# A change to a kernel

A Trainium2 kernel in Tile. Each change is traced through the code before it is run; then its result is given, and at the end why.

## The inputs

The reference program's inputs, by name, type and shape:

~~~text
x: float32 [8, 256, 128]
ctx_512: float32 [8, 1601, 64]
L0_xattn_Wq: float32 [128, 128]
L0_xattn_bq: float32 [128]
L0_xattn_Wk: float32 [64, 128]
L0_xattn_bk: float32 [128]
L0_xattn_Wv: float32 [64, 128]
L0_xattn_bv: float32 [128]
L0_xattn_Wo: float32 [128, 128]
L0_xattn_bo: float32 [128]
L0_ffn_gamma1: float32 [128]
L0_ffn_Wq: float32 [128, 128]
L0_ffn_bq: float32 [128]
L0_ffn_Wdown: float32 [128, 64]
L0_ffn_bdown: float32 [64]
L0_ffn_Wup: float32 [64, 256]
L0_ffn_bup: float32 [256]
L0_ffn_Wo: float32 [128, 128]
L0_ffn_bo: float32 [128]
L0_ffn_gamma2: float32 [128]
L0_ffn_Wg: float32 [128, 8]
L0_ffn_bg: float32 [8]
L0_ffn_We: float32 [8, 128, 128]
L1_xattn_Wq: float32 [128, 1024]
L1_xattn_Wk: float32 [64, 1024]
L1_xattn_Wv: float32 [64, 1024]
L1_xattn_Wo: float32 [1024, 128]
L1_xattn_bo: float32 [128]
L1_ffn_w1: float32 [512, 128]
L1_ffn_conv_w: float32 [512, 1, 3]
L1_ffn_conv_b: float32 [512]
L1_ffn_w2: float32 [128, 512]
L2_xattn_Wq: float32 [128, 128]
L2_xattn_bq: float32 [128]
L2_xattn_Wk: float32 [64, 128]
L2_xattn_bk: float32 [128]
L2_xattn_Wv: float32 [64, 128]
L2_xattn_bv: float32 [128]
L2_ffn_macro_w: float32 [128, 4]
L2_ffn_micro_w: float32 [4, 128, 2]
L2_ffn_gate_w: float32 [8, 128, 256]
L2_ffn_up_w: float32 [8, 128, 256]
L2_ffn_down_w: float32 [8, 256, 128]
L3_xattn_Wq: float32 [128, 128]
L3_xattn_Wkv: float32 [256, 64]
L3_xattn_Wo: float32 [128, 128]
L3_ffn_gate_w: float32 [32, 128]
L3_ffn_gate_bias: float32 [32]
L3_ffn_w_gate: float32 [32, 64, 128]
L3_ffn_w_up: float32 [32, 64, 128]
L3_ffn_w_down: float32 [32, 128, 64]
L3_ffn_sh_gate: float32 [128, 128]
L3_ffn_sh_up: float32 [128, 128]
L3_ffn_sh_down: float32 [128, 128]
~~~

## The kernel

This version passes the check below. Parts that the changes do not touch are left out, as marked.

~~~python
from contextlib import ExitStack, contextmanager
import concourse.bass as bass
import concourse.tile as tile
from concourse import mybir
from concourse.masks import make_identity
from concourse._compat import with_exitstack
F32 = mybir.dt.float32
F32R = mybir.dt.float32r
AF = mybir.ActivationFunctionType
ALU = mybir.AluOpType
AX = mybir.AxisListType
P = 128
D = 128
DC = 64
NB = 8
LQ = 256
QT = LQ // P
LK = 1601
NC = (LK + P - 1) // P
LAST = LK - (NC - 1) * P
MAGIC = 12582912.0
# ... lines 22 to 27 stand in the diff
    PS = bass.MemoryType.PSUM
    const = ctx.enter_context(tc.tile_pool(name="const", bufs=1))
    dram = ctx.enter_context(tc.tile_pool(name="dram", bufs=1, space=bass.MemoryType.DRAM))
    ctd = [dram.tile([P, KW], F32, tag=f"ctd{b}", name=f"ctd{b}") for b in range(NB)]
    w3d = [dram.tile([P, 16, P], F32, tag=f"w3d{i}", name=f"w3d{i}") for i in range(3)]
    sel3d = dram.tile([DC, 16, P], F32, tag="sel3d", name="sel3d")
    ps = {}
    big = {}
    @contextmanager
    def psum(**bufs):
        with ExitStack() as es:
            for n, k in bufs.items():
                ps[n] = es.enter_context(tc.tile_pool(name=f"ps_{n}", bufs=k, space=PS))
            yield
            ps.clear()
    def pm():
        return ps["m"].tile([P, 512], F32, tag="m", name="pm")
# ... lines 45 to 58 left out
    def load(name, shape, src, **kw):
        t = const.tile(shape, F32, tag=name, name=name)
# ... lines 61 to 91 left out
    w0q = load("L0_xattn_Wq", [P, D], a["L0_xattn_Wq"])
    w0o = load("L0_xattn_Wo", [P, D], a["L0_xattn_Wo"])
    b0q = column("L0_xattn_bq", D)
    b0k = column("L0_xattn_bk", D)
    b0v = column("L0_xattn_bv", D)
    X = []
    for b in range(NB):
        x = const.tile([P, QT, D], F32, tag=f"x{b}", name=f"x{b}")
        dma(out=x, in_=a["x"][b].rearrange("(j p) d -> p j d", p=P))
        X.append(x)
    b0o = rows("L0_xattn_bo", D)
# ... lines 103 to 116 left out
    def bigtile(name, dt=F32, tag="big", bufs=3):
        return big["pool"].tile([P, 16, P], dt, tag=tag, name=name, bufs=bufs)
# ... lines 119 to 164 left out
        pt = pm()
# ... lines 166 to 168 left out
        pt = pm()
# ... lines 170 to 177 left out
    def layernorm(pool, b):
# ... lines 179 to 182 left out
        for j in range(QT):
            nc.vector.bn_stats(st[:, j, :], X[b][:, j, :])
        for j in range(QT):
            nc.vector.bn_aggr(mv[:, j, :], st[:, j, :])
        nc.scalar.activation(rs, mv[:, :, 1], AF.Sqrt, bias=eps_ln, scale=1.0)
        nc.vector.reciprocal(rs, rs)
        for j in range(QT):
            nc.vector.tensor_scalar(y[:, j, :], X[b][:, j, :], mv[:, j, 0:1], rs[:, j:j + 1],
                                    ALU.subtract, ALU.mult)
        return y
    def layernorm_all(pool, bs=range(NB)):
# ... lines 194 to 197 left out
        for i, b in enumerate(bs):
            for j in range(QT):
                nc.vector.bn_stats(st[:, i, j, :], X[b][:, j, :])
# ... lines 201 to 203 left out
        nc.scalar.activation(rs, mv[:, :, :, 1], AF.Sqrt, bias=eps_ln, scale=1.0)
        nc.vector.reciprocal(rs, rs)
        return mv[:, :, :, 0], rs
    def normalise(pool, b, mean, rs):
        y = pool.tile([P, QT, D], F32, tag="ln_y", name="ln_y")
        for j in range(QT):
            nc.vector.tensor_scalar(y[:, j, :], X[b][:, j, :], mean[:, j:j + 1], rs[:, j:j + 1],
# ... lines 211 to 215 left out
    def guess(pool, x, name):
        r = pool.tile([P, x.shape[-1]], F32, tag=name, name=name)
# ... lines 218 to 221 left out
    def refine(pool, r, x, name, eng=nc.gpsimd):
        t = pool.tile([P, x.shape[-1]], F32, tag=name, name=name)
        for _ in range(3):
# ... lines 225 to 228 left out
    def moments(pool, b):
# ... lines 230 to 232 left out
        for j in range(QT):
            nc.vector.bn_stats(st[:, j, :], X[b][:, j, :])
# ... lines 235 to 243 left out
    EARLY, LATE = ("pe", "act0", "dve"), ("act", "pool")
    def run(steps, names):
        for name in names:
            for step in steps:
                if name in step:
                    step[name]()
# ... lines 250 to 252 left out
    def split_biased(hi, lo, src, bias):
        nc.scalar.activation(hi, src, AF.Identity, bias=bias, scale=1.0)
        nc.vector.scalar_tensor_tensor(lo, src, bias, hi.bitcast(F32), ALU.add, ALU.subtract)
    def wide(n_heads, make_maps, bo, before=None, extra=None):
        with ExitStack() as es:
            one = es.enter_context(tc.tile_pool(name="wi1", bufs=1))
            two = es.enter_context(tc.tile_pool(name="wi2", bufs=2))
            es.enter_context(psum(s=4, t=2, o=1, m=1))
            es.enter_context(tc.manual_schedule())
            A = one.tile([P, n_heads, 2, DC], F32, name="A")
            B = one.tile([P, n_heads, D], F32, name="B")
            ct, v, y, yT, q, own = {}, {}, {}, {}, {}, {}
            def load_batch(b):
                ct[b] = two.tile([P, KW], F32R, tag="ct", name="ct")
                nc.sync.dma_start(out=ct[b].bitcast(F32), in_=ctd[b])
                v[b] = two.tile([P, NC, DC], F32, tag="v", name="v")
                load_context(v[b], b)
            load_batch(0)
            steps = {}
            if before is not None:
# ... lines 273 to 291 stand in the diff
                    run(more_steps[n], EARLY + LATE)
            stats = {}
            def measure(b):
                stats[b] = deviation(two, b)
            def start_batch(b):
                y[b] = normalise(two, b, *stats[b])
                if bo is not None:
                    nc.gpsimd.tensor_tensor(X[b], X[b], bo[:, None, :].to_broadcast([P, QT, D]), ALU.add)
            def turn_y(b):
                yT[b] = flip_tokens(two, y[b], "yT")
            def query(b, h):
                pt = pm()
                nc.tensor.matmul(pt[:, 0:LQ], lhsT=A[:, h, :, :].rearrange("p s c -> p (s c)"), rhs=yT[b],
                                 start=True, stop=True)
                hi, lo = q[b, h] = [two.tile([P, LQ], F32R, tag=n, name=n) for n in ("qh", "ql")]
                src = pt[:, 0:LQ]
                if bias is None:
                    return (lambda: nc.scalar.copy(hi, src),
                            lambda: nc.vector.tensor_tensor(lo, src, hi.bitcast(F32), ALU.subtract))
                qb, kb, kb0 = bias
# ... lines 312 to 314 left out
                def low():
                    nc.vector.scalar_tensor_tensor(lo, src, qb, hi.bitcast(F32), ALU.add, ALU.subtract)
                    own[b] = two.tile([P, QT], F32, tag="own", name="own")
                    nc.vector.tensor_scalar(own[b], pt[:, LQ:LQ + QT], kb0, None, ALU.add)
                return lambda: nc.scalar.activation(hi, src, AF.Identity, bias=qb, scale=1.0), low
# ... lines 320 to 323 left out
            def scores(n, c):
                b, h, j = jobs[n]
                st[n, c] = ps["s"].tile([P, 512], F32, tag="s", name="st")
                at, w = 512 * c, min(512, KW - 512 * c)
                for i in range(2):
                    nc.tensor.matmul(st[n, c][:, 0:w], lhsT=q[b, h][i][:, j * P:(j + 1) * P],
                                     rhs=ct[b][:, at:at + w], start=(i == 0), stop=(i == 1))
            def maximum(n, c):
                if c == 0:
                    ls[n] = two.tile([P, 12], F32, tag="ls", name="ls", bufs=3)
                nc.vector.tensor_reduce(ls[n][:, c:c + 1], st[n, c][:, 0:BANK[c][1]], AX.X, ALU.max)
                if c == 3:
                    shift = ls[n][:, 4:5]
                    nc.vector.tensor_reduce(shift, ls[n][:, 0:4], AX.X, ALU.max, negate=True)
                    if bias is not None:
                        b, _, j = jobs[n]
# ... lines 340 to 342 left out
            def exponentials(n):
                e[n] = two.tile([P, LK], F32, tag="e", name="e")
                for c, (at, w) in enumerate(BANK):
                    nc.scalar.activation(e[n][:, at:at + w], st[n, c][:, 0:w], AF.Exp, bias=ls[n][:, 4:5], scale=1.0,
                                         accum_out=ls[n][:, 5 + c:6 + c])
            turned = {}
            def turn(n, i):
                t = ps["t"].tile([P, 512], F32, tag="t", name="t")
                p = turned[n, i] = two.tile([P, 512], F32, tag="pt", name="pt", bufs=5)
                cs = range(4 * i, min(4 * i + 4, NC))
                m = P if cs[-1] < NC - 1 else LAST
# ... lines 354 to 358 left out
            def values(n, cs):
# ... lines 360 to 362 left out
                for c in cs:
                    m = P if c < NC - 1 else LAST
                    half = slice(DC * (c % 2), DC * (c % 2) + DC)
                    nc.tensor.matmul(o[n][half, 0:P], lhsT=v[b][0:m, c, :],
                                     rhs=turned[n, c // 4][0:m, (c % 4) * P:(c % 4 + 1) * P],
                                     start=(c < 2), stop=(c >= NC - 2))
            def sums(n):
                nc.vector.tensor_reduce(ls[n][:, 9:10], ls[n][:, 5:9], AX.X, ALU.add)
                nc.vector.reciprocal(ls[n][:, 9:10], ls[n][:, 9:10])
            def take(n):
                tail[n] = two.tile([P, P], F32, tag="os", name="os")
# ... lines 374 to 377 left out
            def add(n):
                b, h, j = jobs[n]
                nc.vector.scalar_tensor_tensor(X[b][:, j, :], o[n][:, P:P + D], ls[n][:, 9:10], X[b][:, j, :],
                                               ALU.mult, ALU.add)
            last = len(jobs) - 1
            loads, measures, starts, beside = {}, {}, {}, {}
            for b in range(NB):
                first = b * per_b
# ... lines 386 to 394 left out
            for n in sorted({*loads, *measures, *starts}):
                if n < 0:
# ... lines 397 to 400 left out
                    for b in starts.get(n, []):
# ... lines 402 to 409 left out
            for n, (b, h, j) in enumerate(jobs):
                more = n < last
                for k in loads.get(n, []):
# ... lines 413 to 422 left out
                for k in measures.get(n, []):
                    measure(k)
                for k in starts.get(n, []):
# ... lines 426 to 435 left out
                run(beside.get(n, []), EARLY)
                values(n, range(NC))
                take(n)
                run(beside.get(n, []), LATE)
            project(last)
            add(last)
    def fold(two, A, B, h0, wqT, wkT, wvT, wo, mask, scale):
        hb = mask.shape[1]
        mk = two.tile([P, hb, DC], F32, tag="mk", name="mk")
        nc.vector.tensor_tensor(mk, wkT[:, None, :].to_broadcast([P, hb, DC]),
                                mask[:, :, None].to_broadcast([P, hb, DC]), ALU.mult)
        pt = pm()
        pv = pt[:, 0:hb * DC].rearrange("p (h c) -> p h c", c=DC)
        nc.tensor.matmul(pt[:, 0:hb * DC], lhsT=wqT, rhs=mk.rearrange("p h c -> p (h c)"), start=True, stop=True)
        for s in range(2):
            nc.vector.tensor_scalar(A[:, h0:h0 + hb, s, :], pv, scale, None, ALU.mult)
        mv = two.tile([P, hb, 2, DC], F32, tag="mv", name="mv")
        for s in range(2):
            nc.vector.tensor_tensor(mv[:, :, s, :], wvT[:, None, :].to_broadcast([P, hb, DC]),
                                    mask[:, :, None].to_broadcast([P, hb, DC]), ALU.mult)
        pt = po()
        for h in range(hb):
            nc.tensor.matmul(pt[:, h * D:(h + 1) * D], lhsT=mv[:, h, :, :].rearrange("p s c -> p (s c)"), rhs=wo,
                             start=True, stop=True)
        nc.vector.tensor_copy(B[:, h0:h0 + hb, :], pt[:, 0:hb * D].rearrange("p (h f) -> p h f", f=D))
    def maps1(one, two, A, B):
        def part(k):
            qk1, ov1 = big["1"]
            wqT = two.tile([P, P], F32, tag="wqT", name="wqT")
            wkT = two.tile([P, DC], F32, tag="wkT", name="wkT")
            wvT = two.tile([P, DC], F32, tag="wvT", name="wvT")
            pt = ps["t"].tile([P, 512], F32, tag="t", name="t")
            nc.tensor.transpose(pt[:, 0:P], qk1[:, k, :], ident)
            nc.tensor.transpose(pt[:, P:P + DC], qk1[0:DC, 8 + k, :], ident[0:DC, 0:DC])
            nc.tensor.transpose(pt[:, P + DC:2 * P], ov1[0:DC, 8 + k, :], ident[0:DC, 0:DC])
            nc.scalar.copy(wqT, pt[:, 0:P])
            nc.scalar.copy(wkT, pt[:, P:P + DC])
            nc.scalar.copy(wvT, pt[:, P + DC:2 * P])
            fold(two, A, B, 2 * k, wqT, wkT, wvT, ov1[:, k, :], heads2, 64 ** -0.5)
        return [lambda k=k: part(k) for k in range(8)]
    def maps2(one, two, A, B):
        def whole():
            wqT, wkT = (two.tile([P, P], F32, tag=n, name=n) for n in ("wqT", "wkT"))
            flip(wqT, w2q)
            for s in range(2):
                flip(wkT[:, s * DC:(s + 1) * DC], w2k)
            pt = pm()
            nc.tensor.matmul(pt[:, 0:P], lhsT=wqT, rhs=wkT, start=True, stop=True)
            nc.vector.tensor_copy(A.rearrange("p h s c -> p (h s c)"), pt[:, 0:P])
            nc.vector.tensor_copy(B[:, 0, :], w2v)
            bqs = two.tile([P, P], F32, name="bqs")
            nc.vector.tensor_scalar(bqs, ones, b2q, None, ALU.mult)
            out = one.tile([P, 3], F32, name="biases")
            pt = pm()
            for i, (m, x) in enumerate(((wkT, b2q), (wqT, b2k), (bqs, b2k))):
                nc.tensor.matmul(pt[:, i:i + 1], lhsT=m, rhs=x, start=True, stop=True)
# ... lines 492 to 498 stand in the diff
            two = es.enter_context(tc.tile_pool(name="na2", bufs=2))
            es.enter_context(psum(m=3, s=4, o=1))
            es.enter_context(tc.manual_schedule())
            def bank():
                return ps["s"].tile([P, 512], F32, tag="s", name="st")
            PIECES = [(at, min(512, LK - at)) for at in range(0, LK, 512)]
            K = [[one.tile([P, KW], F32R, tag=f"K{i}{t}", name=f"K{i}{t}") for t in range(2)] for i in range(RING)]
            Q = [[one.tile([P, LQ], F32R, tag=f"Q{i}{t}", name=f"Q{i}{t}") for t in range(2)] for i in range(RING)]
            V = [one.tile([P, NC * 2 * D + 32], F32, tag=f"V{i}", name=f"V{i}") for i in range(2)]
            M = [one.tile([P, QT, 32], F32R, tag=f"M{i}", name=f"M{i}") for i in range(2)]
            y, yT, ct, raw, khl, qhl, od, sums, rs, ot, stats = ({} for _ in range(11))
            def load_raw(b):
                if first:
                    raw[b] = two.tile([P, NC, DC], F32, tag="raw", name="raw", bufs=1)
                    load_context(raw[b], b)
            def load_ct(b):
                ct[b] = one.tile([P, KW], F32R, name="ct")
                if not first:
                    nc.sync.dma_start(out=ct[b].bitcast(F32), in_=ctd[b])
            load_raw(0)
            load_ct(0)
            wk, wv = one.tile([P, P], F32, name="wk2"), one.tile([P, P], F32, name="wv2")
            wkT(bank, wk)
            wvT(bank, wv)
# ... lines 523 to 525 left out
            s0 = layernorm_all(one, [0])
            wkh, wkl, wvh, wvl = (one.tile([P, P], F32R, name=n) for n in ("wkh", "wkl", "wvh", "wvl"))
# ... lines 528 to 530 left out
            zero = one.tile([16, LQ], F32R, name="zero")
# ... lines 532 to 535 left out
            if bq is not None:
                bqs = one.tile([P, 1], F32, name="bqs")
                nc.vector.tensor_scalar(bqs, bq, scale, None, ALU.mult)
            def make_ct(b, ahead=False):
                nat = {}
                def cut(at, w):
                    c0, c1 = at // P, -(-(at + w) // P)
                    n = nat[at] = two.tile([P, 4, 2, DC], F32R, tag="nat", name="nat")
                    m = P if c1 < NC else LAST
                    dst, src = n[0:m, 0:c1 - c0, :, :], raw[b][0:m, c0:c1, :]
# ... lines 546 to 551 left out
                def turn(at, w):
                    pt = bank()
                    c0 = at // P
                    for c in range(c0, -(-(at + w) // P)):
                        m = P if c < NC - 1 else LAST
                        nc.tensor.transpose(pt[:, c * P - at:c * P - at + m],
                                            nat[at][0:m, c - c0, :, :].rearrange("p s d -> p (s d)").bitcast(F32),
                                            ident[0:m, 0:m])
                    nc.scalar.copy(ct[b][:, at:at + w], pt[:, 0:w])
                    if at + w == LK:
                        nc.scalar.copy(ct[b][:, LK:KW], pt[:, w - 1:w])
                        nc.sync.dma_start(out=ctd[b], in_=ct[b].bitcast(F32))
                return ([lambda at=at, w=w: cut(at, w) for at, w in PIECES],
                        [lambda at=at, w=w: turn(at, w) for at, w in PIECES])
            def make_k(b, ahead=False):
                kh, kl = khl[b] = [one.tile([P, KW], F32R, name=n) for n in ("kh", "kl")]
                def part(at, w):
                    pt = bank()
                    for i, u in enumerate((wkh, wkl)):
                        nc.tensor.matmul(pt[:, 0:w], lhsT=u, rhs=ct[b][:, at:at + w], start=(i == 0), stop=(i == 1))
                    hi, lo = kh[:, at:at + w], kl[:, at:at + w]
                    if ahead:
                        if bk is None:
                            split(hi, lo, pt[:, 0:w])
                        else:
                            split_biased(hi, lo, pt[:, 0:w], bk)
                        return
                    k = two.tile([P, 512], F32, tag="k", name="k")
                    if bk is None:
                        nc.scalar.copy(k[:, 0:w], pt[:, 0:w])
                    else:
                        nc.scalar.activation(k[:, 0:w], pt[:, 0:w], AF.Identity, bias=bk, scale=1.0)
                    nc.gpsimd.tensor_copy(hi, k[:, 0:w])
                    nc.gpsimd.tensor_tensor(lo, k[:, 0:w], hi.bitcast(F32), ALU.subtract)
                return [lambda at=at, w=min(512, KW - at): part(at, w) for at, _ in PIECES]
            def make_y(b, ahead=False):
                mean, rstd = stats[b]
                y[b] = two.tile([P, QT, D], F32, tag="ln_y", name="ln_y")
                for j in range(QT):
                    (nc.vector if ahead else nc.gpsimd).tensor_scalar(
                        y[b][:, j, :], X[b][:, j, :], mean[:, j:j + 1], rstd[:, j:j + 1], ALU.subtract, ALU.mult)
            def add_bias(b):
                if bo is not None:
                    nc.gpsimd.tensor_tensor(X[b], X[b], bout[:, None, :].to_broadcast([P, QT, D]), ALU.add)
            def turn_y(b):
                pt = bank()
                for j in range(QT):
                    nc.tensor.transpose(pt[:, j * P:(j + 1) * P], y[b][:, j, :], ident)
                yT[b] = one.tile([P, LQ], F32, name="yT")
                nc.scalar.copy(yT[b], pt[:, 0:LQ])
            def make_q(b, ahead=False):
                pt = bank()
                nc.tensor.matmul(pt[:, 0:LQ], lhsT=wq, rhs=yT[b], start=True, stop=True)
                q = one.tile([P, LQ], F32, name="q")
                if bqs is None:
                    nc.scalar.activation(q, pt[:, 0:LQ], AF.Copy, scale=scale)
                else:
                    nc.scalar.activation(q, pt[:, 0:LQ], AF.Identity, bias=bqs, scale=scale)
                hi, lo = qhl[b] = [two.tile([P, LQ], F32R, tag=n, name=n) for n in ("qh", "ql")]
# ... lines 611 to 615 left out
            def make_v(b):
                def part(at, w):
                    pt = bank()
                    c0, c1 = at // P, -(-(at + w) // P)
                    m = P if c1 < NC else LAST
                    for c in range(c0, c1):
                        for i, u in enumerate((wvh, wvl)):
                            nc.tensor.matmul(pt[0:m, (c - c0) * P:(c - c0 + 1) * P],
                                             lhsT=ct[b][:, c * P:c * P + m], rhs=u,
                                             start=(i == 0), stop=(i == 1))
                    nc.scalar.copy(V[b % 2][0:m, 2 * D * c0:2 * D * c1:2], pt[0:m, 0:(c1 - c0) * P])
                return [lambda at=at, w=w: part(at, w) for at, w in PIECES]
# ... lines 628 to 637 left out
            def maxima(n):
                mx = two.tile([P, QT, 4, 4], F32, tag="mx", name="mx", bufs=3)
                last = KW - 1536
                def pair(t, js, at, w):
                    k, q = K[n % RING][t], Q[n % RING][t]
                    pt = [pm() for g in range(2)]
                    for x, j in enumerate(js):
# ... lines 645 to 648 left out
                    for g in range(2):
                        nc.vector.tensor_reduce(mx[:, js[0]:js[-1] + 1, 2 * t + g, at // 512],
                                                pt[g][:, 0:len(js) * w].rearrange("p (j k) -> p j k", k=w),
                                                AX.X, ALU.max)
                def shift():
                    m = two.tile([P, QT, 4], F32, tag="mxn", name="mxn")
                    nc.vector.tensor_reduce(m, mx, AX.X, ALU.max, negate=True)
# ... lines 656 to 661 left out
            def place_shift(n):
                pt = bank()
                for j in range(QT):
                    nc.tensor.transpose(pt[0:32, j * P:(j + 1) * P], M[n % 2][:, j, :].bitcast(F32), ident)
                st = two.tile([32, LQ], F32, tag="st32", name="st32")
# ... lines 667 to 669 left out
            def finish(b):
                def invert(x):
                    if x == 0:
                        rs[b] = one.tile([P, LQ], F32, name="rs")
                        ot[b] = one.tile([P, LQ], F32, name="ot")
                    at = slice(x * P, (x + 1) * P)
                    nc.vector.reciprocal(rs[b][:, at], sums[b][:, at])
                    nc.gpsimd.tensor_tensor(ot[b][:, at], od[b][:, at], rs[b][:, at], ALU.mult)
                def project():
                    pt = bank()
                    for j in range(QT):
                        nc.tensor.matmul(pt[:, j * D:(j + 1) * D], lhsT=ot[b][:, j * P:(j + 1) * P], rhs=wo,
# ... lines 682 to 687 stand in the diff
            turn_y(0)
            make_q(0, True)
            if first:
                for f, g in zip(*make_ct(0, True)):
                    f()
                    g()
            for f in make_k(0, True):
# ... lines 695 to 706 left out
            rest = layernorm_all(one, range(1, NB))
            for b in range(1, NB):
                stats[b] = tuple(x[:, b - 1, :] for x in rest)
            if bo is not None:
                bvr, bout = one.tile([P, P], F32, name="bvr"), one.tile([P, D], F32, name="bout")
                nc.vector.tensor_scalar(bvr, ones, bv, None, ALU.mult)
                pt = bank()
# ... lines 714 to 732 stand in the diff
                    g()
                load_raw(2)
            nc.gpsimd.memset(V[1], 1.0)
            before = []
            steps = (NC + 1) // 2
            more = maxima(1)
            for n in range(units):
                b, i = divmod(n, 4)
                v = V[b % 2]
                ms = []
                if n == 0:
                    ms += [*more[0], more[1]]
                if n + 2 < units:
                    pairs, shift = maxima(n + 2)
                    ms += [*pairs, shift]
                due = [len(ms) * (x + 1) // (2 * steps) for x in range(2 * steps)]
                done = 0
                beside = []
                if n + 3 < units:
                    beside += [((0.0, 0.25)[t], lambda t=t: place(n + 3, t)) for t in range(2)]
                beside.append((0.3, lambda: load_later(3)))
                if n + 1 < units:
                    beside.append((1.0 if n == 0 else 0.1, lambda: place_shift(n + 1)))
                if b + 1 < NB and i == 0:
                    beside += zip((0.0, 0.2, 0.5, 0.65, 0.8, 1.0),
                                  (lambda: turn_y(b + 1), lambda: make_q(b + 1), *make_k(b + 1)))
                if b + 1 < NB and i == 1:
                    beside += zip((0.2, 0.4, 0.6, 0.8), make_v(b + 1))
                if b and i == 2:
                    beside += zip((0.2, 0.35, 0.6), finish(b - 1))
                if b + 2 < NB and i == 2:
                    load_ct(b + 2)
                    if first:
                        cuts, turns = make_ct(b + 2)
                        beside += zip((0.0, 0.0, 0.4, 0.6), cuts)
                        beside += zip((0.3, 0.5, 0.7, 0.9), turns)
                if b + 3 < NB and i == 3:
# ... lines 770 to 775 stand in the diff
                    sums[b] = two.tile([P, LQ], F32, tag="sums", name="sums")
                cell = {}
                def score(p, t, e):
                    k, q = K[n % RING][t], Q[n % RING][t]
                    cs = range(2 * p, min(2 * p + 2, NC))
                    m = P if cs[-1] < NC - 1 else LAST
                    st = [bank().rearrange("p (j q) -> p j q", q=LQ) for g in range(2)]
                    for j, c in enumerate(cs):
# ... lines 784 to 789 left out
                def values(c, e, cell=cell, i=i, v=v, b=b):
                    if c == 0:
                        cell["o"] = ps["o"].tile([P, LQ], F32, tag="o", name="ov")
                    m = P if c < NC - 1 else LAST
                    for g in range(4):
                        h = 4 * i + g
                        at = 2 * D * c + 32 * (h // 2) + 2 * (h % 2)
                        nc.tensor.matmul(cell["o"][32 * g:32 * g + 32, :], lhsT=v[0:m, at:at + 32],
                                         rhs=e[0:m, g, c % 2, :], start=(c == 0), stop=(c == NC - 1))
                    if c == NC - 1:
                        os = two.tile([P, LQ], F32, tag="os", name="os")
# ... lines 801 to 804 left out
                for p in range(steps):
                    e = two.tile([P, 4, 2, LQ], F32, tag="e", name="e")
                    for t in range(2):
                        score(p, t, e)
                        if before:
                            before.pop(0)()
                        while beside and (beside[0][0] * 2 * steps < 2 * p + t + 1 or p * t == steps - 1):
                            beside.pop(0)[1]()
# ... lines 813 to 815 left out
                    before = [lambda c=c, e=e, values=values: values(c, e)
                              for c in range(2 * p, min(2 * p + 2, NC))]
            for f in before + finish(NB - 1):
                f()
    def attn0():
        def dup(name):
            def load(pb, t):
# ... lines 823 to 829 stand in the diff
                pt = pb()
                nc.tensor.matmul(pt[:, 0:P], lhsT=w3kv[:, i, :, :].rearrange("p s d -> p (s d)"), rhs=ident,
                                 start=True, stop=True)
                nc.vector.tensor_copy(t, pt[:, 0:P])
            return make
        with tc.tile_pool(name="w3", bufs=1) as p:
            w3qT, w3oT = (p.tile([P, P], F32, name=n) for n in ("w3qT", "w3oT"))
            with psum(m=2):
# ... lines 838 to 844 stand in the diff
        def tile_(name, shape):
            t[name] = p.tile(shape, F32, tag=f"f0_{name}", name=f"f0_{name}")
            return t[name]
# ... lines 848 to 858 stand in the diff
            nc.vector.tensor_tensor(tile_(name, [P, QT, n]), t["pt"][:, 0:QT * n].rearrange("p (j d) -> p j d", d=n),
                                    other, ALU.add)
        def rows_of(v, n):
            return v[:, None, :].to_broadcast([P, QT, n])
        def squares(name):
            sq, ss = tile_("sq", [P, D]), tile_("ss", [P, QT])
            for j in range(QT):
# ... lines 866 to 869 left out
        def scaled(name, to):
            refine(p, t["rs"], t["ss"], "f0_nt")
            out = tile_(to, [P, QT, D])
            for j in range(QT):
                nc.gpsimd.tensor_scalar(out[:, j, :], t[name][:, j, :], t["rs"][:, j:j + 1], None, ALU.mult)
        def first_moments():
            t["mean"], t["var"] = moments(p, b)
            t["rv"] = guess(p, t["var"], "f0_rv")
        def evict(name, gamma=None):
            out = tile_(name, [P, LQ])
# ... lines 880 to 886 stand in the diff
        def fold_sum(out, pr, n):
# ... lines 888 to 925 stand in the diff
        def combine(eng, name, n, op):
            m = t[name].shape[1]
            eng.tensor_tensor(t[name], t[name], t[name + "_m"][:, :, None].to_broadcast([P, m, n]), op)
        def inverse(name):
            nc.vector.tensor_reduce(t[name + "_m"], t[name], AX.X, ALU.add)
            nc.vector.reciprocal(t[name + "_m"], t[name + "_m"])
        def gates():
            plus("gate", E, rows_of(bfg, E))
# ... lines 934 to 940 stand in the diff
            for e in range(4):
                nc.vector.scalar_tensor_tensor(X[b][:, j, :], t["pt"][:, e * D:(e + 1) * D],
                                               t["gate"][:, j, 4 * i + e:4 * i + e + 1], X[b][:, j, :],
                                               ALU.mult, ALU.add)
        def y2_done():
            scaled("y2", "h2")
            nc.gpsimd.tensor_tensor(X[b], X[b], t["y2"], ALU.add)
        def exponent(name, s):
            nc.scalar.activation(t[name], t[name], AF.Exp, scale=s)
        steps = {
            0: dict(dve=first_moments, pool=lambda: refine(p, t["rv"], t["var"], "f0_nt")),
            1: dict(dve=lambda: t.update(y=normalise(p, b, t["mean"], t["rv"])), act=lambda: squares("y")),
            2: dict(dve=mean_square, pool=lambda: scaled("y", "h")),
            3: dict(pe=lambda: turn("h"), act=lambda: evict("hT", g1),
                    pool=lambda: nc.gpsimd.tensor_tensor(tile_("yb", [P, QT, D]), t["y"], rows_of(bfo, D), ALU.add)),
            4: dict(pe=lambda: tokens_times("hT", wfq, D), dve=lambda: plus("q", D, rows_of(bfq, D))),
            5: dict(pe=down, act=down_bias),
            6: dict(pe=lambda: tokens_times("dT", wup, 2 * D), dve=lambda: plus("kv", 2 * D, rows_of(bup, 2 * D)),
                    pool=among_heads),
            10: dict(dve=lambda: largest("att", H), pool=lambda: combine(nc.gpsimd, "att", H, ALU.subtract)),
            11: dict(act=lambda: exponent("att", scale)),
            12: dict(dve=lambda: inverse("att"), pool=lambda: (combine(nc.gpsimd, "att", H, ALU.mult), of_values())),
            17: dict(pe=lambda: turn("mix"), act=lambda: evict("mixT")),
            18: dict(pe=lambda: tokens_times("mixT", wfo, D), dve=lambda: plus("y2", D, t["yb"]),
                     act=lambda: squares("y2")),
            19: dict(dve=mean_square, pool=y2_done),
            20: dict(pe=lambda: turn("h2"), act=lambda: evict("h2T", g2)),
            21: dict(pe=lambda: tokens_times("h2T", wfg, E), dve=gates, act=lambda: exponent("gate", 1.0)),
            22: dict(pe=lambda: mixture(0, 0),
                     dve=lambda: (inverse("gate"), combine(nc.vector, "gate", E, ALU.mult), weigh(0, 0))),
        }
        for k, (j, i) in ((23, (0, 1)), (24, (1, 0)), (25, (1, 1))):
            steps[k] = dict(pe=lambda j=j, i=i: mixture(j, i), dve=lambda j=j, i=i: weigh(j, i))
        return steps
    def ternary(w, sm, scaled):
        nc.vector.tensor_reduce(sm[:, 0:1], w, AX.X, ALU.add, apply_absolute_value=True)
        pt = pm()
# ... lines 978 to 988 left out
    def ffn1_weights():
        t = {}
        def turn(w):
            t["pt"] = pm()
            for c in range(4):
                nc.tensor.transpose(t["pt"][:, c * P:(c + 1) * P], w[:, c, :], ident)
        def take(dst):
            nc.scalar.copy(dst.rearrange("p c d -> p (c d)"), t["pt"])
        def flat(w):
            return w.rearrange("p c d -> p (c d)")
        return [dict(pe=lambda: ternary(flat(w1r), sm12[:, 0, :], True)),
                dict(pe=lambda: ternary(flat(w2r), sm12[:, 1, :], False)),
                dict(pe=lambda: turn(w1r), act=lambda: take(w1r)),
                dict(pe=lambda: turn(w2r), act=lambda: take(w2T))]
    def ffn1(p, b):
        t = {}
        def scales(at, src, half):
            sc = t["sc"] = p.tile([P, 2, QT], F32, name="f1_sc") if at[0] == 0 else t["sc"]
            up, dn = (sc[:, i, at[0]:at[-1] + 1] for i in range(2))
            nc.vector.tensor_reduce(dn, src, AX.X, ALU.max, apply_absolute_value=True)
            nc.vector.tensor_scalar(dn, dn, 0.5 if half else 1.0, 1e-5, ALU.mult, ALU.max)
            nc.vector.reciprocal(up, dn)
            nc.vector.tensor_scalar(up, up, 63.5 if half else 127.0, None, ALU.mult)
            if half:
# ... lines 1013 to 1018 left out
        def norm():
            refine(p, t["rs"], t["var"], "f1_nt")
            y = t["y"] = p.tile([P, QT, D], F32, name="f1_y")
            for j in range(QT):
                nc.gpsimd.tensor_scalar(y[:, j, :], X[b][:, j, :], t["mean"][:, j:j + 1], t["rs"][:, j:j + 1],
# ... lines 1024 to 1032 left out
                nc.tensor.transpose(t["pt"][:, j * P:(j + 1) * P], t["y"][:, j, :], ident)
# ... lines 1034 to 1041 left out
                nc.tensor.matmul(t["pt"][:, x * LQ:(x + 1) * LQ], lhsT=w1r[:, 2 * i + x, :], rhs=t["yT"],
                                 start=True, stop=True)
        def middle(i):
            for x in range(2):
                c = 2 * i + x
                nc.scalar.activation(t["h"][:, c, :], t["pt"][:, x * LQ:(x + 1) * LQ], AF.Identity,
                                     bias=cb[:, c, :], scale=cw[:, c, 1:2])
        def sides(i):
            for x in range(2):
                c = 2 * i + x
                h, to = t["pt"][:, x * LQ:(x + 1) * LQ], t["h"][:, c, :]
# ... lines 1053 to 1065 left out
                nc.tensor.transpose(t["pt"][:, c * P:(c + 1) * P], t["h"][:, c, j * P:(j + 1) * P], ident)
# ... lines 1067 to 1073 left out
                nc.tensor.transpose(t["pt"][:, c * P:(c + 1) * P], t["r"][:, j, c * P:(c + 1) * P], ident)
# ... lines 1075 to 1082 left out
                    nc.tensor.matmul(t["pt"][:, j * D:(j + 1) * D], lhsT=t["rT"][:, j, c * P:(c + 1) * P],
                                     rhs=w2T[:, c, :], start=(c == 0), stop=(c == 3))
        def done():
            for j in range(QT):
                nc.vector.scalar_tensor_tensor(X[b][:, j, :], t["pt"][:, j * D:(j + 1) * D], t["sc"][:, 1, j:j + 1],
                                               X[b][:, j, :], ALU.mult, ALU.add)
# ... lines 1089 to 1100 left out
    def beside1(es):
        p = es.enter_context(tc.tile_pool(name="f1", bufs=1))
        at = {27 + i: [step] for i, step in enumerate(ffn1_weights())}
# ... lines 1104 to 1106 left out
        free = [k for k in range(32) if k not in F1_AT]
# ... lines 1108 to 1130 left out
        m = chosen[0] = pool.tile([P, T, n], F32, tag=f"first{n}", name="first")
# ... lines 1132 to 1199 left out
    def experts(wr, n_r, route, n_e, wg, wu, wd, sel, shared):
        W = T * P
        LAG = 6
        with ExitStack() as es:
            one = es.enter_context(tc.tile_pool(name="exw", bufs=1))
# ... lines 1205 to 1215 left out
            def prepare(k):
                fast = k == 0
# ... lines 1218 to 1266 left out
            def hidden(k, c):
                g, u, _, _ = chunks[c]
# ... lines 1269 to 1322 left out
    def prepare3():
        raw, turned = {}, {}
# ... lines 1325 to 1375 left out
    with tc.tile_pool(name="big", bufs=1) as big["pool"]:
# ... lines 1377 to 1382 left out
    with tc.tile_pool(name="big3", bufs=1) as big["pool"]:
# ... lines 1384 to 1402 left out
~~~

## The check

Each version is built for the chip and then run in the instruction-level simulator with its race detector on. The run must end, and the outputs must be finite and agree with the reference within bounds. A version can fail by a data race, a semaphore race, a deadlock, NaN or inf, wrong values, a read of memory that it has not written, or a refusal by the build. The simulator fills memory that was never written with NaN and refuses most reads of bytes that still belong to an earlier tile. Tile gives a tile its slot at its first write; tiles of one tag take their slots in the order in which the code first writes them, while other ready work may be reordered; a deadlock over slots is found when the kernel is built.

## Change 1, to the kernel above

~~~diff
--- before.py
+++ after.py
@@ -22,6 +22,7 @@
 TAKEN = -3.0e38
 KW = LK + 1
 RING = 4
+AFTER = 26
 @with_exitstack
 def decoder_kernel(ctx: ExitStack, tc: tile.TileContext, a: dict, out: bass.AP):
     nc = tc.nc
@@ -273,19 +274,10 @@
                 bp = es.enter_context(tc.tile_pool(name="before", bufs=1))
                 steps = {b: before(bp, b) for b in range(1, NB)}
             with tc.tile_pool(name="fold", bufs=2) as fp:
-                if before is not None:
-                    steps[0] = before(bp, 0, fp)
                 bias = None
                 maps = make_maps(one, fp, A, B)
-                if steps:
-                    todo = [steps[0][k] for k in sorted(steps[0])]
-                    for x, step in enumerate(todo):
-                        run([step], EARLY + LATE)
-                        for f in maps[x * len(maps) // len(todo):(x + 1) * len(maps) // len(todo)]:
-                            bias = f() or bias
-                else:
-                    for f in maps:
-                        bias = f() or bias
+                for f in maps:
+                    bias = f() or bias
             more_steps = extra(es) if extra is not None else {}
             for n in sorted(more_steps):
                 if n < 0:
@@ -492,7 +484,7 @@
             nc.vector.tensor_copy(out, pt[:, 0:3])
             return tuple(out[:, i:i + 1] for i in range(3))
         return [whole]
-    def narrow(wq, wkT, wvT, wo, bq, bk, bv, bo, first):
+    def narrow(wq, wkT, wvT, wo, bq, bk, bv, bo, first, after=None):
         scale = 8 ** -0.5
         with ExitStack() as es:
             one = es.enter_context(tc.tile_pool(name="na1", bufs=1))
@@ -682,6 +674,31 @@
                                          start=True, stop=True)
                     nc.vector.tensor_tensor(X[b], pt[:, 0:QT * D].rearrange("p (j d) -> p j d", d=D), X[b], ALU.add)
                 return [lambda: invert(0), lambda: invert(1), project]
+            class Scratch:
+                PARTS = (("ct", KW), ("raw", NC * DC), ("nat", 512), ("nat", 512), ("k", 512), ("k", 512))
+                SAME = dict(f0_h2="f0_h", f0_h2T="f0_hT", f0_mixT="f0_q", f0_y2="f0_dT")
+                def __init__(self):
+                    self.whole = [((one if t == "ct" else two).tile([P, n], F32, tag=t, name=f"left_{t}",
+                                                                    bufs=1 if t in ("ct", "raw") else 2), n)
+                                  for t, n in self.PARTS]
+                    self.free = [n for _, n in self.PARTS]
+                    self.at = {}
+                def tile(self, shape, dt, tag=None, name=None, bufs=None):
+                    n = 1
+                    for x in shape[1:]:
+                        n *= x
+                    tag = self.SAME.get(tag or name, tag or name)
+                    if tag not in self.at:
+                        i = min((i for i in range(len(self.free)) if self.free[i] >= n), key=lambda i: self.free[i])
+                        self.at[tag] = i, self.PARTS[i][1] - self.free[i], n
+                        self.free[i] -= n
+                    i, at, room = self.at[tag]
+                    assert n <= room
+                    t = self.whole[i][0][0:shape[0], at:at + n]
+                    if len(shape) > 2:
+                        axes = " ".join(f"a{x}" for x in range(len(shape) - 1))
+                        t = t.rearrange(f"p ({axes}) -> p {axes}", **{f"a{x}": v for x, v in enumerate(shape[1:])})
+                    return t
             units = NB * 4
             stats[0] = tuple(x[:, 0, :] for x in s0)
             make_y(0, True)
@@ -714,19 +731,19 @@
                 nc.tensor.matmul(pt[:, 0:D], lhsT=bvr, rhs=wo, start=True, stop=True)
                 nc.vector.tensor_tensor(bout, pt[:, 0:D], bo, ALU.add)
             add_bias(0)
-            for f in make_v(0):
-                f()
             make_y(1)
             add_bias(1)
             for n in (1, 2):
                 for t in range(2):
                     place(n, t)
-            load_ct(1)
             pairs, shift = maxima(0)
             for f in pairs:
                 f()
             shift()
             place_shift(0)
+            for f in make_v(0):
+                f()
+            load_ct(1)
             if first:
                 for f, g in zip(*make_ct(1)):
                     f()
@@ -770,6 +787,12 @@
                     beside.append((0.0, lambda: load_raw(b + 3)))
                 if b + 2 < NB and i == 3:
                     beside.append((0.5, lambda: (make_y(b + 2), add_bias(b + 2))))
+                if after is not None and n >= AFTER:
+                    if n == AFTER:
+                        late = after(Scratch(), bank)
+                    per = 2 * steps
+                    beside += [((x - per * (n - AFTER)) / per, lambda x=x: run([late[x]], EARLY + LATE))
+                               for x in late if x // per == n - AFTER]
                 beside.sort(key=lambda x: x[0])
                 if i == 0:
                     od[b] = two.tile([P, LQ], F32, tag="od", name="od")
@@ -823,7 +846,11 @@
                 for i in range(2):
                     nc.sync.dma_start(out=t[i * DC:(i + 1) * DC, :], in_=a[name])
             return load
-        narrow(w0q, dup("L0_xattn_Wk"), dup("L0_xattn_Wv"), w0o, b0q, b0k, b0v, b0o, True)
+        narrow(w0q, dup("L0_xattn_Wk"), dup("L0_xattn_Wv"), w0o, b0q, b0k, b0v, b0o, True, first_ffn0)
+    F0_AT = {0: 0, 1: 4, 2: 6, 3: 11, 4: 13, 5: 15, 6: 17, 10: 38, 11: 42, 12: 44, 17: 66, 18: 68, 19: 70, 20: 75,
+             21: 77, 22: 79, 23: 80, 24: 82, 25: 83}
+    def first_ffn0(p, bank):
+        return {F0_AT[k]: step for k, step in ffn0(p, 0, bank).items()}
     def attn3():
         def flipped(i):
             def make(pb, t):
@@ -838,7 +865,7 @@
                 flip(w3qT, w3q)
                 flip(w3oT, w3o)
             narrow(w3qT, flipped(0), flipped(1), w3oT, None, None, None, None, False)
-    def ffn0(p, b, fast_pool=None):
+    def ffn0(p, b, bank=pm):
         H, HD, E = 16, 8, 8
         scale = HD ** -0.5
         t = {}
@@ -848,11 +875,11 @@
         def both(n):
             return [slice(j * n, (j + 1) * n) for j in range(QT)]
         def turn(name):
-            pt = t["pt"] = pm()
+            pt = t["pt"] = bank()
             for j, to in enumerate(both(P)):
                 nc.tensor.transpose(pt[:, to], t[name][:, j, :], ident)
         def tokens_times(name, w, n):
-            pt = t["pt"] = pm()
+            pt = t["pt"] = bank()
             for at, to in zip(both(P), both(n)):
                 nc.tensor.matmul(pt[:, to], lhsT=t[name][:, at], rhs=w, start=True, stop=True)
         def plus(name, n, other):
@@ -880,7 +907,7 @@
             nc.scalar.activation(out, t["pt"][:, 0:LQ], AF.Copy if gamma is None else AF.Identity,
                                  scale=1.0 if gamma is None else gamma)
         def down():
-            t["pt"] = pm()
+            t["pt"] = bank()
             nc.tensor.matmul(t["pt"][0:64, 0:LQ], lhsT=wdn, rhs=t["hT"], start=True, stop=True)
         def down_bias():
             nc.scalar.activation(tile_("dT", [64, LQ]), t["pt"][0:64, 0:LQ], AF.Identity, bias=bdn, scale=1.0)
@@ -888,38 +915,37 @@
             m = pr.shape[1]
             while n > 1:
                 n //= 2
-                to = out if n == 1 else p.tile([P, 1024], F32, tag=f"f0_half{m * n}", name="half")[:, 0:m * n]
                 if n > 1:
-                    to = to.rearrange("p (m d) -> p m d", d=n)
+                    to = p.tile([P, m * n], F32, tag=f"f0_half{n}", name="half").rearrange("p (m d) -> p m d", d=n)
                     nc.gpsimd.tensor_tensor(to, pr[:, :, 0:n], pr[:, :, n:2 * n], ALU.add)
                 else:
+                    to = out
                     nc.gpsimd.tensor_tensor(to, pr[:, :, 0], pr[:, :, 1], ALU.add)
                 pr = to
-        def products(out, j, shape, x, y):
-            fast = b == 0 and j == 1
-            pr = (fast_pool if fast else p).tile([P, H * H * HD], F32, tag=f"f0_pr{fast}", name="pr",
-                                                 bufs=1)
-            (nc.vector if fast else nc.gpsimd).tensor_tensor(
-                pr.rearrange("p (a b c) -> p a b c", b=shape[2], c=shape[3]), x.to_broadcast(shape), y.to_broadcast(shape),
-                ALU.mult)
-            flat = pr.rearrange("p (m c) -> p m c", c=shape[3])
-            if fast:
-                nc.vector.tensor_reduce(out, flat, AX.X, ALU.add)
-            else:
-                fold_sum(out, flat, shape[3])
+        def products(out, shape, x, y):
+            some = H if b else H // 4
+            per = shape[2] * shape[3]
+            for h in range(0, H, some):
+                pr = p.tile([P, some * per], F32, tag="f0_pr", name="pr")
+                part = [P, some] + shape[2:]
+                nc.gpsimd.tensor_tensor(pr.rearrange("p (a b c) -> p a b c", b=shape[2], c=shape[3]),
+                                        x[:, h:h + some].to_broadcast(part),
+                                        (y[:, h:h + some] if y.shape[1] > 1 else y).to_broadcast(part), ALU.mult)
+                fold_sum(out[:, h * shape[2]:(h + some) * shape[2]], pr.rearrange("p (m c) -> p m c", c=shape[3]),
+                         shape[3])
         def among_heads():
             att = tile_("att", [P, QT * H, H])
             for j in range(QT):
                 qj = t["q"][:, j, :].rearrange("p (h d) -> p h d", d=HD)
                 kj = t["kv"][:, j, :].rearrange("p (g s d) -> p g s d", s=2, d=HD)[:, :, 0, :]
-                products(att[:, j * H:(j + 1) * H, :].rearrange("p h g -> p (h g)"), j, [P, H, H, HD],
+                products(att[:, j * H:(j + 1) * H, :].rearrange("p h g -> p (h g)"), [P, H, H, HD],
                          qj[:, :, None, :], kj[:, None, :, :])
         def of_values():
             mix = tile_("mix", [P, QT, D])
             for j in range(QT):
                 aj = t["att"][:, j * H:(j + 1) * H, :]
                 vj = t["kv"][:, j, :].rearrange("p (g s d) -> p s d g", s=2, d=HD)[:, 1, :, :]
-                products(mix[:, j, :], j, [P, H, HD, H], aj[:, :, None, :], vj[:, None, :, :])
+                products(mix[:, j, :], [P, H, HD, H], aj[:, :, None, :], vj[:, None, :, :])
         def largest(name, n):
             m = t[name].shape[1]
             nc.vector.tensor_reduce(tile_(name + "_m", [P, m]), t[name], AX.X, ALU.max)
@@ -934,7 +960,7 @@
             largest("gate", E)
             combine(nc.vector, "gate", E, ALU.subtract)
         def mixture(j, i):
-            t["pt"] = pm()
+            t["pt"] = bank()
             nc.tensor.matmul(t["pt"], lhsT=t["h2T"][:, j * P:(j + 1) * P],
                              rhs=wfe[:, 4 * i:4 * i + 4, :].rearrange("d e f -> d (e f)"), start=True, stop=True)
         def weigh(j, i):
~~~

### Trace

1. Hunks in diff order.
 - `AFTER = 26`, a constant.
 - `wide`: batch 0's steps and the interleave with the maps go; `for f in maps: bias = f() or bias` stays. Pools `before` and `fold`.
 - `narrow(..., after=None)`.
 - `class Scratch`: views over the tags `ct`, `raw`, `nat`, `k`.
 - `make_v(0)` and `load_ct(1)` move behind `place_shift(0)`. Tags `ct` and `s`, buffer `V[0]`.
 - Unit loop: from n = 26 the steps of `after(Scratch(), bank)` join `beside`.
 - `attn0` passes `first_ffn0`; `F0_AT` maps step numbers to slots.
 - `ffn0`: `pm()` becomes `bank()`; `fold_sum` and `products` work in parts; tags `f0_pr`, `f0_half{n}`.

2. `wide`. Who now runs batch 0? `steps` holds keys 1 to 7. Batch 0 was run in full by the removed `todo` loop, so a second run from the left-out lines 386 to 394 would have added to X[0] twice; those lines are not printed. `measure(0)` reads X[0] after `narrow` has ended, so the updates must have been issued there (step 4). `maps1` gives eight parts that return None and `maps2` one tuple, so `bias` comes out as before. `fold` loses a 2048-column tile. The order of parts does not matter: each `part(k)` writes its own two heads of A and B, from `2 * k` on.

3. Reordered prologue. Could `ct[1]` overwrite `ct[0]` before `make_v(0)` reads it? Tag `ct` has one slot. In the new order `make_v(0)` reads `ct[b][:, c * P:c * P + m]`, then `load_ct(1)` comes, so the first write of `ct[1]` (the DMA, or `turn` in `make_ct(1)`) follows all readers of `ct[0]`. `maxima(0)` reads K[0] and Q[0], and `place_shift(0)` reads M[0]; neither reads V. The first reader of V[0] is `values` at n = 0, behind the new place. The fill of V[0] is in lines left out, before the hunk, so moving `make_v(0)` later cannot put it ahead of that fill. Closed by `for f in make_v(0):` standing before `load_ct(1)`.

4. Timing of the added steps. `steps` = 7, so `per` = 14. Values of `F0_AT` run to 83; 83 // 14 = 5, so the last lands in n = 31, the last unit. At n = 26 slots 0 to 13 are taken (0, 4, 6, 11, 13); slot 38 goes to n = 28 with fraction 10/14; 83 to n = 31 with 13/14. The flush `p * t == steps - 1` holds at p = 6, t = 1, so none is left over. `late` is set at n = 26 and the lambdas bind `x=x`. Is X[0] final by then? `finish(0)` is queued at b = 1, i = 2, that is n = 6, and its `project` adds to X[0]; `add_bias(0)` is in the prologue. Later `finish` calls touch other batches. Closed.

5. Are the borrowed slots free at n = 26?
 - `ct`: `load_ct(b + 2)` last runs at n = 22 for b = 7; readers are `make_k(7)` at n = 24 and `make_v(7)` at n = 25, plus the store to `ctd[7]`.
 - `nat`: last in `make_ct(7)` at n = 22.
 - `raw`: `load_raw(7)` at n = 19, read by the cuts at n = 22.
 - `k`: `make_k(7)` at n = 24.
 At n = 26 `b + 2 < NB` is 8 < 8, false; no further tile of these tags is made. `nat` and `k` have two slots and Scratch takes two tiles of each; first writes come in creation order, checked in step 6. Tile waits for the former tile's accessors, the store included.

6. Does everything fit, and can two live values share bytes? Free columns: 1602, 832, 512, 512, 512, 512. The small moment tiles go to part 2; their sizes are partly left out, but with 12 + 4 and a few more, roughly 490 stay. `ln_y` 256, `f0_sq` 128 and the 2-column tiles go to part 2, leaving about 98. `f0_h` 256 and `f0_hT` 256 fill part 3. `f0_yb` and `f0_q` fill part 4. `f0_dT` takes half of part 5. `f0_kv` 512 takes `raw`, leaving 320. `f0_att` 512 and `f0_pr` 512 leave 578 of `ct`. `f0_half4`: 64 * 4 = 256, rest of part 5. `f0_half2`: 128, `raw` down to 192. `f0_att_m` 32 fits part 2. `f0_mix` 256 leaves 322 of `ct`; `f0_half8` 32 * 8 = 256 leaves 66. `f0_gate` 16 fits. First writes run part 2, 3, then 4, 5: the tags' order is kept.

7. Shared tags in `SAME`. `h2` over `h`: `h` is last read by `turn("h")`, step 3; `h2` written in step 19. `h2T` over `hT`: last read in `down`, step 5; written in step 20. `mixT` over `q`: last read in `among_heads`, step 6; written in 17. `y2` over `dT`: last read by the `kv` matmul, step 6; written in 18, and the slot is a full 128-partition slice cut by `shape[0]`. All are 256 columns, so `assert n <= room` holds. They are regions of one Tile tile, so write-after-read edges are drawn. Would a nameless tile collide under key None? The calls printed carry a name; those in `moments` and `mean_square` are left out.

8. `products` in parts. For b = 0, `some` = 4, `per` = 16 * 8 = 128 both times, so `pr` has 512 columns. In `among_heads`, h = 0 writes `out[:, 0:64]`, h = 12 writes `out[:, 192:256]`; `m` = 64 matches. `y.shape[1]` is 1, so `kj[:, None]` is broadcast whole. In `of_values` `shape[2]` = 8, output 32 columns per part, last 96 to 128, `m` = 32; halves 8, 4, 2 need 256, 128, 64, within their rooms. For b >= 1, `some` = 16, `pr` 2048; half tags need 1024, 512, 1024 at most against three of 1024 before, so no growth. Every column of a half is written by `tensor_tensor` before it is read. `pr` is rewritten by the next part after the prior reads, ordered as one region. Operands are SBUF on GpSimd; the Trainium skill's PSUM page bars that engine from PSUM, and PSUM is read here only by `plus`, `evict`, `down_bias`, `weigh` on VectorE and ScalarE.

9. Banks and deadlock. `bank()` uses tag `s`, four slots. Each step with a `pe` part allocates one bank and its reader is issued in the same `run` (`pe`, then `dve` or `act`): step 3 `turn` then `evict`, step 22 `mixture` then `weigh`. So no added bank outlives its step. Does a reader wait on later code? `weigh(0, 0)` waits on `inverse("gate")`, whose input is the step 21 exponent, earlier. Long GpSimd chains delay `att` but hold no bank. Widths: 512 columns at most (`kv`, `mixture`), one bank. Every wait points backward in program order, so the slot waits form no cycle.

10. Names. `bank=pm` is evaluated at the `def`, after `pm` exists. `Scratch.__init__` uses `one`, `two` as closures and `self.PARTS`. `rearrange` gets `a0`, `a1` with all sizes. `first_ffn0` calls `ffn0` only once `attn0()` runs; that the feed-forward weights are bound and loaded by then stands in left-out lines, though Tile orders any such load that stands earlier in the code before the matmuls.

11. Weighing. The riskiest access is Scratch's first write into `ct`, closed by `make_v(7)` at n = 25 being its last reader outside the store. No fault was found in the printed lines; the remainder rests on unseen tile calls and load places. The forecast is a pass.

Verdict before the run: it passes the check (chance of passing: 84 in 100).

### Result

The version passed the check.

## Why change 1 passed

A near version deadlocked:

~~~text
DeadlockException: Deadlock detected!
Tile ct_423 (needed by I-552, InstTensorCopy from kernel.py::560) is waiting for a slot of tag 'ct' (without tag= or offset=, a tile's tag is its name) of pool 'na1' (bufs=1); all of that tag's slots are held by ct_202.
Tile st_590 (needed by I-592, InstMatmult from kernel.py::789) is waiting for a slot of tag 's' of pool 'ps_s' (bufs=4); all of that tag's slots are held by st_547, st_556, st_565, st_574.
If the tiles on a line above must be live at the same time, raise bufs= for their tag or give some of them another tag.
  line 1403, in kernel: nc = build({n: v.shape for n, v in inputs.items()})
  line 1396, in build: with tile.TileContext(nc) as tc:
~~~

From that version to this one (the hunks that bear on the fault; 14 others are left out):

~~~diff
--- before.py
+++ after.py
@@ -726,7 +742,7 @@
             shift()
             place_shift(0)
-            first_values = make_v(0)
-            for f in first_values[0:2]:
+            for f in make_v(0):
                 f()
+            load_ct(1)
             if first:
                 for f, g in zip(*make_ct(1)):
@@ -750,6 +766,4 @@
                 done = 0
                 beside = []
-                if n == 0:
-                    beside += [((0.0, 0.1)[x], f) for x, f in enumerate(first_values[2:4])]
                 if n + 3 < units:
                     beside += [((0.0, 0.25)[t], lambda t=t: place(n + 3, t)) for t in range(2)]
~~~

The tightest place is the hand-over of the single `ct` slot in the prologue. The language rule decides it: a tile takes its slot at its first write, once the former tile's accessors are done. In the first call of `narrow` that first write is `nc.scalar.copy(ct[b][:, at:at + w], pt[:, 0:w])` in `turn`. Here `for f in make_v(0): f()` runs all four parts before it, so every reader of `ct[0]` precedes the four turns.

The near version ran only `first_values[0:2]` there and queued `first_values[2:4]` beside unit 0. Its message says ct_423, needed by I-552 (an InstTensorCopy), waits for ct_202. The four held `s` slots st_547, st_556, st_565 and st_574 are likely the banks of the four turns, whose copies into `ct[1]` cannot start. The next bank, st_590 for I-592 (an InstMatmult, likely in `score`), then waits for `s`. The remaining parts of `make_v(0)`, which would release ct_202, come after `score(p, t, e)` in the code and need banks of the same tag. That closes the cycle.

The kernel before the change was protected likewise: its whole `make_v(0)` stood before `load_ct(1)`. The build finds such a cycle, so no program reached a chip.

The trace in hindsight. Step 3 decided it: all of `make_v(0)` stands before the first write of `ct[1]`. It asked about an overwrite, though, while Tile turns that order into a slot wait; the cycle between `ct` and the four `s` banks was not drawn, and step 9 examined banks only for the added steps. Recounted and right: last slot 83 in unit 31 at 13/14, `make_v(7)` at unit 25, the 512-column `f0_pr`, and the space left in each part. Steps 2, 3, 6, 7 and 10 leaned on left-out lines: what `wide` runs for batch 0, where `V[0]` is filled, the small tiles of `moments`, and where the weights load. The pass settles those for the simulator; a chip was not run.

To carry over. When work that reads a one-slot tile is deferred past the first write of its successor, check whether the writers already hold every PSUM bank that the deferred readers, or the work ahead of them, need.
